# A change to a kernel

A Trainium2 kernel in raw Bass. Each change is traced through the code before it is run; then its result is given, and at the end why.

## The inputs

From the reference program:

~~~python
kernel_name = 'mk_seq_postln_d1_jaxref_r8_44db34'
~~~

The reference program's inputs, by name, type and shape:

~~~text
L0_attn_hidden_states: float32 [2, 1024, 512]
L0_attn_up_w: float32 [128, 512]
L0_attn_gate_w: float32 [128, 512]
L0_attn_local_point: float32 [128]
L0_attn_local_approx_output: float32 [512, 128]
L0_attn_fuse_weight: float32 [512, 128, 6]
L0_attn_discount_factor: float32 [6]
L0_attn_ffn_gate_w: float32 [1248, 512]
L0_attn_ffn_up_w: float32 [1248, 512]
L0_attn_ffn_down_w: float32 [512, 1248]
L0_ffn_c1_w: float32 [16, 512]
L0_ffn_c2_w: float32 [1792, 16]
L0_ffn_w1: float32 [1792, 512]
L0_ffn_w2t: float32 [1792, 512]
~~~

## The kernel

This version passes the check below. Parts that the changes do not touch are left out, as marked.

~~~python
from contextlib import ExitStack, contextmanager
import concourse.bass as bass
from concourse import mybir
F32 = mybir.dt.float32
F16 = mybir.dt.float16
BF16 = mybir.dt.bfloat16
I32 = mybir.dt.int32
U8 = mybir.dt.uint8
ALU = mybir.AluOpType
ACT = mybir.ActivationFunctionType
AX = mybir.AxisListType
ABSMAX = bass.bass_isa.ReduceOp.absmax
P = 128
TOKENS, H, S, G = 2048, 512, 128, 6
F1, F2, RANK, SPARSITY = 1248, 1792, 16, 32
THD, EPS = 2.5, 1e-5
KC = H // P
GT = 512
GROUPS = TOKENS // GT
TPG = GT // P
C1 = -(-F1 // P)
C2 = F2 // P
U1, U2 = C1 // 2, C2 // 2
BLOCKS = F2 // SPARSITY
COPIES = P // RANK
# ... lines 26 to 29 left out
W2_SLOT, W1_SLOT = 2 * H, 3 * H
W2_AT = 0
AUX_AT = W2_AT + C2 * W2_SLOT
# ... lines 33 to 49 stand in the diff
        self.engine, self.sem, self.base, self.n = engine, sem, 0, 0
    def did(self, instruction):
        instruction.then_inc(self.sem, 1)
        self.n += 1
    def settle(self):
        self.engine.wait_ge(self.sem, self.base + self.n)
    @contextmanager
    def loop(self, start, end, per):
        base, n = self.base, self.n
# ... lines 59 to 62 left out
        self.base, self.n = base, n + (end - start) * per
def program(nc, x, x_t, ug_t, point, discount, fuse_t, w1_all, c1_rep, c2_rep, w2_all, consts, out):
    ctx = ExitStack()
    with ctx:
        def sb(name, shape, dt):
            return ctx.enter_context(nc.sbuf_tensor(name, shape, dt))
        def sem(name):
            return ctx.enter_context(nc.semaphore(name))
        big = sb("big", [P, 2 * BIG_WORDS], F16)
        big16, big32 = big[:, :], big[:, :].bitcast(F32)
        rows = sb("rows", [P, GROUPS * TPG, H], F32)
        xs = sb("xs", [P, GROUPS * 2 * KC * GT], F16)
        work = sb("work", [P, 2 * 3072], F16)
        work32 = work[:, :].bitcast(F32)
        c2_stack = sb("c2_stack", [P, F2], BF16)
        c1_parts = sb("c1_parts", [P, 2 * KC * P], F16)
        const_sb = sb("const_sb", [P, CONST_COLS], F32)
        ident16 = sb("ident16", [P, P], F16)
        rev16 = sb("rev16", [P, SPARSITY], F16)
        winner = sb("winner", [P, GROUPS * TPG, BLOCKS], U8)
# ... lines 83 to 91 stand in the diff
        w_max, w_exp, w_scale, w_inv = sc[:, 28:30], sc[:, 30:32], sc[:, 32:34], sc[:, 34:36]
        gate_out, up_out, down_out = sc[:, 36:40], sc[:, 40:44], sc[:, 44:48]
        spare, hid_out = sc[:, 48:52], sc[:, 52:53]
        factor = sc[:, 53:53 + G]
        c1_part, c1_all, c1_exp, c1_scale, c1_inv = [sc[:, i:i + 1] for i in range(59, 64)]
# ... lines 97 to 109 stand in the diff
            at = 2 * W1_AT + k * 2 * H + part * H
            return lambda a, n: big16[:, bass.ds(s * (2 * W1_SLOT) + (at + a), n)]
        def w2_part(c, k, part):
            at = 2 * W2_AT + k * 2 * H + part * H
            return lambda a, n: big16[:, bass.ds(c * (2 * W2_SLOT) + (at + a), n)]
        def x_part16(g, part, kc, a=0, n=GT):
            return xs[:, bass.ds(g * (2 * KC * GT) + ((part * KC + kc) * GT + a), n)]
# ... lines 117 to 126 stand in the diff
        z_rest = words(a32 + H, P)
        z_hi = big16[:, a16 + 256:a16 + 384].bitcast(BF16)
        z_mid = big16[:, a16 + 384:a16 + 512].bitcast(BF16)
        z_stack = big16[:, a16 + 512:a16 + 640].bitcast(BF16)
# ... lines 131 to 133 left out
        lower16 = words(a32 + H + 1248, P // 2).bitcast(BF16)
# ... lines 135 to 139 left out
        pa, pb, pick_a, pick_b = bank("pa"), bank("pb"), bank("pick_a"), bank("pick_b")
        acc = [bank(f"acc{t}") for t in range(TPG)]
        pick_bank = [pick_a, pick_b]
        fuse_in = [sem(f"fuse_in{i}") for i in range(3)]
        vectors_in, small_in, c2_in = sem("vectors_in"), sem("small_in"), sem("c2_in")
        first_in = [sem(f"first_in{kc}") for kc in range(KC)]
        xt_in = [sem("xt_in0"), sem("xt_in1")]
        rows_in = [sem(f"rows_in{g}") for g in range(GROUPS)]
        w1_in = [sem("w1_in0"), sem("w1_in1")]
# ... lines 149 to 175 stand in the diff
        @block.sync
        def _(sp):
            for kc in range(KC):
                sp.dma_start(ug[:, kc * 2 * S:(kc + 1) * 2 * S], ug_t[:, kc * 2 * S:(kc + 1) * 2 * S]).then_inc(first_in[kc], 16)
                sp.dma_start(xt[0][:, kc * GT:(kc + 1) * GT], x_t[:, kc, 0:GT]).then_inc(first_in[kc], 16)
            def load_xt(g):
                sp.dma_start(xt[g % 2].rearrange("p (k t) -> p k t", k=KC),
                             x_t[:, :, g * GT:(g + 1) * GT]).then_inc(xt_in[g % 2], 16)
            def load_rows(g):
                sp.dma_start(rows[:, g * TPG:(g + 1) * TPG, :],
# ... lines 186 to 198 stand in the diff
                load_rows(1 + i)
                g = 2 + i
                sp.wait_ge(delta_pre_ready, g - 1)
                sp.wait_ge(xlo_ready, g - 1)
# ... lines 203 to 220 left out
        def _(pe):
# ... lines 222 to 228 left out
            def second_product(pair, j, weights, first, last, done=None, free=None):
                for t in range(TPG):
                    if free is not None:
                        pe.wait_ge(banks_added, free(t))
                    if t == 0 or free is not None:
                        apart(pe, tensor_passed)
                    for ap, wp in ((0, 0), (0, 1), (1, 0)):
                        mm = nc.tensor.matmul(acc[t][:, :], act_part(pair, j, ap, t * P, P), weights(wp)(0, H),
                                              start=(first and ap == wp), stop=(last and ap == 1))
# ... lines 238 to 268 stand in the diff
                for part in range(2):
                    for kc in range(KC):
                        mm = nc.tensor.transpose(dst[:, :].bitcast(F16)[:, part * H + kc * P:part * H + (kc + 1) * P],
                                                 x1_part[part][:, kc * P:(kc + 1) * P], ident16[:, :])
                mm.then_inc(x1t_ready, 1)
# ... lines 274 to 304 left out
            def down(g, u, kind, tile=None):
                before = g * U1 + u - 1
                for j in range(2):
# ... lines 308 to 311 left out
                    second_product(before, j, lambda part: w1_part(slot, 2, part), first, last,
                                   done=down_ready if last else None,
                                   free=(lambda t: added(1, g - 1, t)) if first else None)
                    if tile is not None:
                        if j == 0:
# ... lines 317 to 346 stand in the diff
                    c = (u - 1) * 2 + j if kind != "last" else C2 - 2 + j
                    pe.wait_ge(act_lo, N1 + before * 2 + j + 1)
                    first, last = kind == "first" and j == 0, kind == "last" and j == 1
# ... lines 350 to 404 left out
                    unit2(g, 3 * i + 2, z2(tile), none, s(tile, 0), "middle")
                    unit2(g, 3 * i + 3, s(tile, 1), none, s(tile, 2), "middle")
                    if i == 0:
                        unit2(g, 4, s(tile, 3), none, none, "middle")
# ... lines 409 to 419 left out
            for t in range(TPG):
                for j in range(2):
                    for ap, wp in ((0, 0), (0, 1), (1, 0)):
                        mm = nc.tensor.matmul(acc[t][:, :], act_part(before + GROUPS * U1, j, ap, t * P, P),
                                              w2_part(C2 - 2 + j, 1, wp)(0, H), start=False, stop=(j == 1 and ap == 1))
                mm.then_inc(sparse_ready, 1)
# ... lines 426 to 441 stand in the diff
                               scale=x_scale[:, bass.ds(g, 1)]).then_inc(xhi_ready, 1)
            def w1_high(d0, d1):
                for d in range(d0, d1):
                    s = C1 - 1 - d
                    for k in range(3):
                        if d:
# ... lines 448 to 464 stand in the diff
                    n = g * C1 + u * 2 + j
                    act.wait_ge(gate_ready, n + 1)
                    if not start:
                        act.wait_ge(act_lo, n - 1)
                    apart(act, act_passed)
                    act.activation(act32[j], pa[:, :], ACT.Silu, scale=gate_out[:, bass.ds(g, 1)]).then_inc(silu_ready, 1)
# ... lines 471 to 474 left out
                    act.activation(act_part(pair, j, 0), act32[j], ACT.Copy).then_inc(act_hi, 1)
                    if weights is not None and j == 0:
                        w2_high(weights, weights + 1)
                    if tile is not None:
                        if j == 0:
                            x1_high(tile)
# ... lines 481 to 487 stand in the diff
                act.activation(x1_part[0], rows[:, bass.ds(tile, 1), :].rearrange("p a m -> p (a m)"), ACT.Copy,
                               scale=X1_SCALE).then_inc(x1_hi, 1)
            def x1t_copy(g, t, src):
# ... lines 491 to 493 left out
                act.activation(dst[:, :, bass.ds(t * P, P)], src[:, :].bitcast(F16).rearrange("p (k t) -> p k t", k=2 * KC),
                               ACT.Copy).then_inc(x1t_copied, 1)
            def w2_high(c0, c1):
                act.wait_ge(w_scaled, 2)
                with act.Fori(c0, c1) as c:
                    for k in range(2):
                        act.wait_ge(w2_lo, c * 2 + (k + 1))
# ... lines 501 to 511 stand in the diff
                    swiglu(g, u, tile=g * TPG + u - (TPG + 1))
                swiglu(g + 1, 0)
            with act.Fori(1, U1) as u:
# ... lines 515 to 534 left out
                with act.Fori(0, U2) as u:
                    hidden(g, u)
        @block.gpsimd
# ... lines 538 to 555 stand in the diff
        @block.vector
        def _(dve):
            v = nc.vector
# ... lines 559 to 563 left out
            def power_scales(m, e, s, inv, signal):
                m, e, s, inv = (a.bitcast(I32) for a in (m, e, s, inv))
                step(v.tensor_scalar(e, m, 0x7F800000, None, ALU.bitwise_and))
                settle()
                step(v.tensor_scalar(e, e, float((127 - 40) << 23), float((127 + 40) << 23), ALU.max, ALU.min))
                settle()
                step(v.tensor_scalar(inv, e, float(-(TOP << 23)), None, ALU.add))
                v.tensor_scalar(s, e, -1.0, float((254 + TOP) << 23), ALU.mult, ALU.add).then_inc(signal, 1)
            def take_tile(tile, t, scalar):
                r = rows[:, bass.ds(tile, 1), :].rearrange("p a m -> p (a m)")
                v.scalar_tensor_tensor(out=r, in0=acc[t][:, :], scalar=scalar, in1=r,
                                       op0=ALU.mult, op1=ALU.add).then_inc(banks_added, 1)
# ... lines 576 to 597 stand in the diff
                v.tensor_reduce(w_part[:, col:col + 1], src[:, i * half:(i + 1) * half], axis=AX.X, op=ALU.max,
                                apply_absolute_value=True).then_inc(max_part, 1)
            def w1_low(d0, d1):
                for d in range(d0, d1):
                    s = C1 - 1 - d
                    for k in range(3):
                        dve.wait_ge(w1_hi, 3 * d + k + 1)
                        v.scalar_tensor_tensor(out=w1_part(s, k, 1)(0, H), in0=w1_raw[:, s * W1_SLOT + k * H:s * W1_SLOT + (k + 1) * H],
                                               scalar=w_scale[:, 0:1], in1=w1_part(s, k, 0)(0, H),
                                               op0=ALU.mult, op1=ALU.subtract).then_inc(w1_lo, 1)
            def scale_phase1():
                dve.wait_ge(max_ready, MAX_ORDER.index(("w", 1)) + 1)
                step(v.tensor_tensor(w_max[:, 0:1], w_all[:, 0:1], w_all[:, 1:2], ALU.max))
                settle()
                power_scales(w_max[:, 0:1], w_exp[:, 0:1], w_scale[:, 0:1], w_inv[:, 0:1], w_scaled)
            def scale_phase1_sums():
                dve.wait_ge(w_scaled, 1)
                dve.wait_ge(x_scaled, GROUPS)
                settle()
                step(v.tensor_scalar(gate_out, x_inv, w_inv[:, 0:1], None, ALU.mult))
                step(v.tensor_scalar(up_out, x_scale, w_scale[:, 0:1], 2.0 ** -59, ALU.mult, ALU.mult))
                settle()
                step(v.scalar_tensor_tensor(out=spare, in0=gate_out, scalar=2.0 ** 59, in1=gate_out, op0=ALU.mult, op1=ALU.mult))
# ... lines 621 to 682 stand in the diff
                dve.wait_ge(silu_ready, n + 1)
                v.scalar_tensor_tensor(out=act32[j], in0=pb[:, :], scalar=up_out[:, bass.ds(g, 1)], in1=act32[j],
                                       op0=ALU.mult, op1=ALU.mult).then_inc(swiglu_ready, 1)
# ... lines 686 to 722 left out
            def x1_low(tile):
                dve.wait_ge(x1_hi, tile + 1)
                v.scalar_tensor_tensor(out=x1_part[1], in0=rows[:, bass.ds(tile, 1), :].rearrange("p a m -> p (a m)"),
                                       scalar=X1_SCALE, in1=x1_part[0], op0=ALU.mult, op1=ALU.subtract).then_inc(x1_lo, 1)
            def stack_z(tile, src):
                dve.wait_ge(z_ready, tile + 1)
# ... lines 729 to 747 stand in the diff
                s = src[:, 0:PICK_COLS].rearrange("p (b j) -> p b j", j=SPARSITY)
                h = hit[b].rearrange("p (b j) -> p b j", j=SPARSITY)
# ... lines 750 to 759 left out
            def w2_low(c0, c1):
                dve.wait_ge(w_scaled, 2)
                with dve.Fori(c0, c1) as c:
                    for k in range(2):
                        dve.wait_ge(w2_hi, c * 2 + (k + 1))
# ... lines 765 to 792 stand in the diff
                swiglu(g, u, 0)
                pick(tile, 1, pick_b)
                if nxt is not None:
                    x1_low(nxt)
                pick(tile, 2, pick_a)
                swiglu(g, u, 1)
                pick(tile, 3, pick_b)
            TILE_STEPS = Z_STEPS + PICKS * PICK_STEPS
            def group1(g):
                moments(g - 1, 1)
                swiglu(g, 1, 0)
                normalise(g - 1, x1_ready)
                swiglu(g, 1, 1)
                x1_low(g * TPG - TPG)
                with steps.loop(2, U1, TILE_STEPS) as u:
                    unit1(g, u, (g - 1) * TPG + (u - 2), (g - 1) * TPG + (u - 1))
# ... lines 809 to 871 left out
def constants():
    import numpy as np
# ... lines 874 to 883 stand in the diff
           L0_ffn_c1_w, L0_ffn_c2_w, L0_ffn_w1, L0_ffn_w2t):
    import numpy as np
# ... lines 886 to 889 left out
    X = a(L0_attn_hidden_states).reshape(TOKENS, H)
# ... lines 891 to 897 left out
    down = padded(a(L0_attn_ffn_down_w), 1).T.reshape(C1, P, H).transpose(1, 0, 2)
    w1 = chunks_first(a(L0_ffn_w1)).reshape(P, C2, H)
    w2 = a(L0_ffn_w2t).reshape(C2, P, H).transpose(1, 0, 2)
    fuse = np.concatenate([a(L0_attn_local_approx_output)[:, :, None], a(L0_attn_fuse_weight)], axis=2)
# ... lines 902 to 911 left out
        "c2_rep": np.tile(a(L0_ffn_c2_w).T, (COPIES, 1)),
# ... lines 913 to 922 left out
~~~

## The check

Each version is built for the chip and then run in the instruction-level simulator with its race detector on. The run must end, and the outputs must be finite and agree with the reference within bounds. A version can fail by a data race, a semaphore race, a deadlock, NaN or inf, wrong values, a read of memory that it has not written, or a refusal by the build. The simulator fills memory that was never written with NaN and refuses most reads of bytes that still belong to an earlier tile.

## Change 1, to the kernel above

~~~diff
--- before.py
+++ after.py
@@ -33,17 +33,19 @@
 AUX_WORDS = 2048
 W1_AT = AUX_AT + AUX_WORDS
 BIG_WORDS = W1_AT + C1 * W1_SLOT
+TERMS = G + 1
+RING = 3
 XT_AT = W2_AT
 FUSE_AT = XT_AT + 2 * KC * GT
-UG_AT = FUSE_AT + (G + 1) * H
+UG_AT = FUSE_AT + (TERMS + 1) * H
 TERM_AT = UG_AT + KC * 2 * S
-DELTA_AT = TERM_AT + (G + 1) * GT
-assert DELTA_AT + 3 * GT <= AUX_AT
+assert TERM_AT + TERMS * GT <= W1_AT - W1_SLOT
 TOP = 13
 X1_SCALE = 2.0 ** 9
 HID_SCALE = 2.0 ** -17
-CONST_COLS = 6 + SPARSITY + P
-MAX_ORDER = [("x", 0), ("c1", 0), ("x", 1), ("w", 0), ("x", 2), ("w", 1), ("x", 3), ("w", 2)]
+CONST_COLS = 4 + SPARSITY + P
+MAX_ORDER = [("x", 0), ("t", 0), ("c1", 0), ("x", 1), ("t", 1), ("w", 0), ("x", 2), ("t", 2), ("w", 1), ("x", 3), ("t", 3),
+             ("w", 2)]
 LOWER = 2.0 ** 34
 class Steps:
     def __init__(self, engine, sem):
@@ -83,9 +85,10 @@
         point_sb = sb("point_sb", [P, 1], F32)
         disc_sb = sb("disc_sb", [P, G], F32)
         sc = sb("sc", [P, 64], F32)
-        small = sb("small", [P, 44], F32)
-        slice_mask = [const_sb[:, i:i + 1] for i in range(6)]
-        ident32 = const_sb[:, 6 + SPARSITY:6 + SPARSITY + P]
+        small = sb("small", [P, 88], F32)
+        z_later, z_last, c2_later, c2_last = [const_sb[:, i:i + 1] for i in range(4)]
+        rev32 = const_sb[:, 4:4 + SPARSITY]
+        ident32 = const_sb[:, 4 + SPARSITY:4 + SPARSITY + P]
         x_part, x_all = sc[:, 0:4], sc[:, 4:8]
         w_part, w_all = sc[:, 8:12], sc[:, 12:16]
         x_exp, x_scale, x_inv = sc[:, 16:20], sc[:, 20:24], sc[:, 24:28]
@@ -97,13 +100,24 @@
         stats = small[:, 0:24].rearrange("p (t s) -> p t s", t=TPG)
         mv = small[:, 24:32].rearrange("p (t s) -> p t s", t=TPG)
         ve, y, ya = small[:, 32:36], small[:, 36:40], small[:, 40:44]
+        t_part, t_all = small[:, 44:48], small[:, 48:52]
+        t_exp, t_scale, t_inv, t_in = small[:, 52:56], small[:, 56:60], small[:, 60:64], small[:, 64:68]
+        f_part, f_max, f_exp, f_scale, f_inv = small[:, 68:71], small[:, 71:72], small[:, 72:73], small[:, 73:74], small[:, 74:75]
+        fuse_scale = small[:, 75:75 + TERMS]
+        u_max, d_max, d_two, k_two, factor_max = [small[:, i:i + 1] for i in range(82, 87)]
         def words(at, n):
             return big32[:, at:at + n]
         xt = [words(XT_AT + i * KC * GT, KC * GT) for i in range(2)]
-        fuse = [words(FUSE_AT + m * H, H) for m in range(G + 1)]
+        fuse_raw = [words(FUSE_AT + (m + 1) * H, H) for m in range(TERMS)]
         ug = words(UG_AT, KC * 2 * S)
-        term = [words(TERM_AT + m * GT, GT) for m in range(G + 1)]
-        delta, keep, delta_keep = [words(DELTA_AT + i * GT, GT) for i in range(3)]
+        def fuse_part(m, part):
+            at = 2 * (FUSE_AT + m * H) + part * H
+            return big16[:, at:at + H]
+        def term_part(m, part, a=0, n=GT):
+            at = 2 * (TERM_AT + m * GT) + part * GT + a
+            return big16[:, at:at + n]
+        term = [work32[:, i * GT:(i + 1) * GT] for i in range(RING)]
+        delta, keep, delta_keep = [work32[:, (RING + i) * GT:(RING + i + 1) * GT] for i in range(3)]
         w1_raw = words(W1_AT - W1_SLOT, C1 * W1_SLOT)
         w2_raw = words(W2_AT + W2_SLOT, C2 * W2_SLOT)
         def w1_part(s, k, part):
@@ -117,10 +131,11 @@
         act32 = [work32[:, j * GT:(j + 1) * GT] for j in range(2)]
         def act_part(pair, j, part, a=0, n=GT):
             return work[:, bass.ds((pair % 2) * (4 * GT) + (4 * GT + (2 * j + part) * GT + a), n)]
-        c2_raw = work32[:, 0:F2]
-        c2_round = work[:, 2 * F2:3 * F2].bitcast(BF16)
-        assert 3 * F2 <= 6144
-        c1_raw = xs[:, (GROUPS - 1) * 2 * KC * GT:(GROUPS - 1) * 2 * KC * GT + 2 * KC * P].bitcast(F32)
+        def spare_x(g, a, n):
+            return xs[:, g * 2 * KC * GT + a:g * 2 * KC * GT + a + n]
+        c2_raw = spare_x(GROUPS - 2, 0, 2 * F2).bitcast(F32)
+        c1_raw = spare_x(GROUPS - 1, 0, 2 * KC * P).bitcast(F32)
+        c2_round = spare_x(GROUPS - 1, 2 * KC * P, F2).bitcast(BF16)
         a32 = AUX_AT
         x1_part = [big16[:, 2 * a32 + i * H:2 * a32 + (i + 1) * H] for i in range(2)]
         a16 = 2 * (a32 + H)
@@ -149,27 +164,37 @@
         w2_in = [sem("w2_in0"), sem("w2_in1")]
         out_done = sem("out_done")
         u_ready, delta_pre_ready, taylor_ready = sem("u_ready"), sem("delta_pre_ready"), sem("taylor_ready")
+        term_used = sem("term_used")
         gate_ready, up_ready, down_ready = sem("gate_ready"), sem("up_ready"), sem("down_ready")
         x1t_ready, z_ready, score_ready = sem("x1t_ready"), sem("z_ready"), sem("score_ready")
         hid_ready, sparse_ready = sem("hid_ready"), sem("sparse_ready")
-        factor_ready, fuse_scaled, u_copied, xhi_ready = sem("factor_ready"), sem("fuse_scaled"), sem("u_copied"), sem("xhi_ready")
+        factor_ready, fuse_hi, u_copied, xhi_ready = sem("factor_ready"), sem("fuse_hi"), sem("u_copied"), sem("xhi_ready")
+        term_hi, c2_cast = sem("term_hi"), sem("c2_cast")
         silu_ready, act_hi = sem("silu_ready"), sem("act_hi")
         w1_hi, w2_hi = sem("w1_hi"), sem("w2_hi")
         x1_hi, x1t_copied, c1_hi = sem("x1_hi"), sem("x1t_copied"), sem("c1_hi")
-        act_lo, max_ready = sem("act_lo"), sem("max_ready")
+        act_lo, max_ready, term_lo = sem("act_lo"), sem("max_ready"), sem("term_lo")
         vstep = sem("vstep")
         delta_ready, terms_ready, banks_added = sem("delta_ready"), sem("terms_ready"), sem("banks_added")
+        u_measured, term_scaled, fuse_scaled, fuse_lo, c2_rest = [
+            sem(n) for n in ("u_measured", "term_scaled", "fuse_scaled", "fuse_lo", "c2_rest")]
         max_part, x_scaled, w_scaled, xlo_ready = sem("max_part"), sem("x_scaled"), sem("w_scaled"), sem("xlo_ready")
         w1_lo, w2_lo, swiglu_ready = sem("w1_lo"), sem("w2_lo"), sem("swiglu_ready")
         x1_ready, x1_lo, z_stacked, score_used = sem("x1_ready"), sem("x1_lo"), sem("z_stacked"), sem("score_used")
         c1_scaled, c1_lo = sem("c1_scaled"), sem("c1_lo")
+        f_scaled, t_scaled = sem("f_scaled"), sem("t_scaled")
         c2_stacked, mask_ready, rows_out = sem("c2_stacked"), sem("mask_ready"), sem("rows_out")
-        W2_UNIT, W2_FIRST = 5, 2
-        W1_EARLY = 3
+        W2_UNIT, W2_FIRST = 6, 2
+        W1_EARLY, W1_UNIT = 4, 2
         N1 = GROUPS * C1
         def added(phase, g, t):
             return TPG * (1 + GROUPS * phase) + TPG * g + (t + 1)
         act_passed, vector_passed, tensor_passed = sem("act_passed"), sem("vector_passed"), sem("tensor_passed")
+        FUSE_LOADS = ((0, 2), (2, 4), (4, TERMS))
+        def u_bank(g):
+            return (pa, pick_a)[g % 2]
+        def delta_bank(g):
+            return (pb, pick_b)[g % 2]
         def apart(engine, passed):
             engine.sem_inc(passed, 1)
         block = ctx.enter_context(nc.Block())
@@ -186,13 +211,13 @@
                              x[g * GT:(g + 1) * GT, :].rearrange("(t p) m -> p t m", p=P)).then_inc(rows_in[g], 16)
             for dst, src in ((point_sb[:, :], point), (disc_sb[:, :], discount)):
                 sp.dma_start(dst, src).then_inc(vectors_in, 16)
-            for i, (m0, m1) in enumerate(((0, 1), (1, 4), (4, G + 1))):
-                sp.dma_start(words(FUSE_AT + m0 * H, (m1 - m0) * H), fuse_t[:, m0 * H:m1 * H]).then_inc(fuse_in[i], 16)
+            for i, (m0, m1) in enumerate(FUSE_LOADS):
+                sp.dma_start(words(FUSE_AT + (m0 + 1) * H, (m1 - m0) * H), fuse_t[:, m0 * H:m1 * H]).then_inc(fuse_in[i], 16)
+            load_xt(1)
             for dst, src in ((const_sb[:, :], consts), (c1_raw, c1_rep)):
                 sp.dma_start(dst, src).then_inc(small_in, 16)
-            load_xt(1)
+            sp.dma_start(c2_raw, c2_rep).then_inc(c2_in, 16)
             load_rows(0)
-            sp.dma_start(c2_raw, c2_rep).then_inc(c2_in, 16)
             half = C1 // 2 * W1_SLOT
             for i in range(2):
                 sp.dma_start(w1_raw[:, i * half:(i + 1) * half], w1_all[:, i * half:(i + 1) * half]).then_inc(w1_in[i], 16)
@@ -238,31 +263,39 @@
                     if done is not None:
                         mm.then_inc(done, 1)
             ug_v = ug.rearrange("p (k s) -> p k s", k=KC)
-            def phase0(g, i):
-                for dst, col, done in ((pa, 0, u_ready), (pb, S, delta_pre_ready)):
+            def up_and_delta(g):
+                if g:
+                    pe.wait_ge(xt_in[g % 2], (g + 1) // 2 * 16)
+                if g >= 2:
+                    pe.wait_ge(u_copied, g - 1)
+                    pe.wait_ge(delta_ready, g - 1)
+                for dst, col, done in ((u_bank(g), 0, u_ready), (delta_bank(g), S, delta_pre_ready)):
                     for kc in range(KC):
                         if g == 0 and col == 0:
                             pe.wait_ge(first_in[kc], 32)
-                        mm = nc.tensor.matmul(dst[:, :], ug_v[:, kc, col:col + S], xt[i][:, kc * GT:(kc + 1) * GT],
+                        mm = nc.tensor.matmul(dst[:, :], ug_v[:, kc, col:col + S], xt[g % 2][:, kc * GT:(kc + 1) * GT],
                                               start=(kc == 0), stop=(kc == KC - 1))
                     mm.then_inc(done, 1)
-                for m in range(G + 1):
-                    if m == 0:
-                        pe.wait_ge(u_copied, g + 1)
-                        pe.wait_ge(fuse_in[0], 16)
-                        pe.wait_ge(banks_added, g * TPG + TPG)
-                    else:
-                        pe.wait_ge(terms_ready, g * G + m)
-                        pe.wait_ge(fuse_scaled, m)
+            def taylor(g):
+                for m in range(TERMS):
+                    pe.wait_ge(term_lo, g * TERMS + m + 1)
+                    if g == 0:
+                        pe.wait_ge(fuse_lo, m + 1)
                     for t in range(TPG):
-                        mm = nc.tensor.matmul(acc[t][:, :], term[m][:, t * P:(t + 1) * P], fuse[m],
-                                              start=(m == 0), stop=(m == G))
+                        if m == 0:
+                            pe.wait_ge(banks_added, g * TPG + t + 1)
+                        for tp, fp in ((0, 0), (0, 1), (1, 0)):
+                            mm = nc.tensor.matmul(acc[t][:, :], term_part(m, tp, t * P, P), fuse_part(m, fp),
+                                                  start=(m == 0 and tp == fp), stop=(m == G and tp == 1))
                         if m == G:
                             mm.then_inc(taylor_ready, 1)
+                    if m < G:
+                        mm.then_inc(term_used, 1)
+            up_and_delta(0)
             for g in range(GROUPS):
-                if g:
-                    pe.wait_ge(xt_in[g % 2], (g + 1) // 2 * 16)
-                phase0(g, g % 2)
+                if g + 1 < GROUPS:
+                    up_and_delta(g + 1)
+                taylor(g)
             def transposes(tile, dst, free):
                 pe.wait_ge(x1_lo, tile + 1)
                 pe.wait_ge(score_used, free)
@@ -317,30 +350,34 @@
                             transposes(tile, pick_a, tile * PICKS + 3)
                         else:
                             z_product(tile, g - 1, u - 1, pick_b, tile * PICKS + 4)
-            pe.wait_ge(xlo_ready, GROUPS)
-            pe.wait_ge(c1_lo, 1)
-            pe.wait_ge(c2_stacked, 1)
-            pe.wait_ge(banks_added, added(0, GROUPS - 1, TPG - 1))
-            pe.wait_ge(w1_lo, 3 * 2)
-            pe.wait_ge(u_copied, GROUPS)
-            pe.wait_ge(delta_ready, GROUPS)
-            unit1(0, 0, start=True)
-            pe.wait_ge(w1_lo, 3 * C1)
-            def group1(g, picks):
-                t = (lambda u: (g - 1) * TPG + (u - 1)) if picks else (lambda u: None)
+            def group1(g):
+                def t(u):
+                    return (g - 1) * TPG + (u - 1)
                 unit1(g, 1)
                 down(g, 1, "first", t(1))
                 with pe.Fori(2, U1) as u:
                     unit1(g, u, t(u - 1))
                     down(g, u, "middle", t(u))
-            group1(0, False)
+            pe.wait_ge(xlo_ready, 1)
+            pe.wait_ge(u_copied, GROUPS)
+            pe.wait_ge(delta_ready, GROUPS)
+            for u in range(U1):
+                pe.wait_ge(w1_lo, 3 * 2 * (u + 1))
+                unit1(0, u, start=(u == 0))
+                if u == 1:
+                    pe.wait_ge(banks_added, added(0, GROUPS - 1, TPG - 1))
+                if u:
+                    down(0, u, "first" if u == 1 else "middle")
+            pe.wait_ge(c1_lo, 1)
+            pe.wait_ge(c2_stacked, 1)
+            pe.wait_ge(xlo_ready, GROUPS)
             unit1(1, 0)
             down(1, 0, "last")
             with pe.Fori(1, GROUPS - 1) as g:
-                group1(g, True)
+                group1(g)
                 unit1(g + 1, 0, g * TPG - 1)
                 down(g + 1, 0, "last")
-            group1(GROUPS - 1, True)
+            group1(GROUPS - 1)
             def second2(g, u, kind, after_first):
                 before = g * U2 + u - 1
                 for j in range(2):
@@ -426,16 +463,30 @@
         @block.scalar
         def _(act):
             act.wait_ge(vectors_in, 16 * 2)
-            def copy_u(g):
+            act.activation(factor, disc_sb[:, :], ACT.Exp, scale=-1.0).then_inc(factor_ready, 1)
+            def fuse_high(m):
+                if m:
+                    act.wait_ge(fuse_lo, m)
+                act.activation(fuse_part(m, 0), fuse_raw[m], ACT.Copy, scale=fuse_scale[:, m:m + 1]).then_inc(fuse_hi, 1)
+            def terms_high(g):
                 act.wait_ge(u_ready, g + 1)
-                act.activation(term[0], pa[:, :], ACT.Copy).then_inc(u_copied, 1)
-            act.activation(factor, disc_sb[:, :], ACT.Exp, scale=-1.0).then_inc(factor_ready, 1)
-            act.wait_ge(factor_ready, 1)
-            for m in range(1, G + 1):
-                act.wait_ge(fuse_in[1 + (m > 3)], 16)
-                if m == 3:
-                    copy_u(0)
-                act.activation(fuse[m], fuse[m], ACT.Copy, scale=factor[:, m - 1:m]).then_inc(fuse_scaled, 1)
+                act.wait_ge(term_scaled, g + 1)
+                if g:
+                    act.wait_ge(term_lo, g * TERMS + 1 - RING)
+                act.activation(term[g * TERMS % RING], u_bank(g)[:, :], ACT.Copy, scale=t_in[:, g:g + 1]).then_inc(u_copied, 1)
+                for m in range(TERMS):
+                    n = g * TERMS + m
+                    if m:
+                        act.wait_ge(terms_ready, g * G + m)
+                    else:
+                        act.wait_ge(u_copied, g + 1)
+                    if g and m < G:
+                        act.wait_ge(term_used, (g - 1) * G + m + 1)
+                    elif g:
+                        act.wait_ge(taylor_ready, g * TPG)
+                    act.activation(term_part(m, 0), term[n % RING], ACT.Copy).then_inc(term_hi, 1)
+                    if g == 0:
+                        fuse_high(m)
             def x_hi(g, i):
                 act.wait_ge(x_scaled, g + 1)
                 act.activation(xs[:, bass.ds(g * (2 * KC * GT), KC * GT)], xt[i], ACT.Copy,
@@ -448,17 +499,21 @@
                             act.wait_ge(w1_lo, 3 * (d - 1) + k + 1)
                         act.activation(w1_part(s, k, 0)(0, H), w1_raw[:, s * W1_SLOT + k * H:s * W1_SLOT + (k + 1) * H],
                                        ACT.Copy, scale=w_scale[:, 0:1]).then_inc(w1_hi, 1)
+            act.wait_ge(fuse_scaled, 1)
             for g in range(GROUPS):
-                if g:
-                    copy_u(g)
-                x_hi(g, g % 2)
+                terms_high(g)
                 if g == 0:
                     act.wait_ge(c1_scaled, 1)
                     act.activation(c1_parts[:, 0:KC * P], c1_raw, ACT.Copy, scale=c1_scale).then_inc(c1_hi, 1)
-                if g == 2:
-                    act.wait_ge(w_scaled, 1)
-                    w1_high(0, W1_EARLY)
-            w1_high(W1_EARLY, C1)
+                    act.wait_ge(c2_in, 16)
+                    act.activation(c2_round, c2_raw, ACT.Copy).then_inc(c2_cast, 1)
+                    act.wait_ge(c2_rest, 1)
+                    act.activation(c2_round, c2_raw, ACT.Copy).then_inc(c2_cast, 1)
+                if g >= 2:
+                    act.wait_ge(c2_stacked, 1)
+                x_hi(g, g % 2)
+            act.wait_ge(w_scaled, 1)
+            w1_high(0, W1_EARLY)
             def swiglu(g, u, start=False, tile=None, weights=None):
                 pair = g * U1 + u
                 for j in range(2):
@@ -481,7 +536,7 @@
                         else:
                             x1t_copy(g - 1, u - 1, pick_a)
                 if weights is not None:
-                    w2_high(weights + W2_FIRST, min(weights + W2_UNIT, C2))
+                    w2_high(weights + W2_FIRST, W2_UNIT if weights == 0 else C2)
             def x1_high(tile):
                 act.wait_ge(x1_ready, tile + 1)
                 apart(act, act_passed)
@@ -501,11 +556,11 @@
                         apart(act, act_passed)
                         act.activation(w2_part(c, k, 0)(0, H), big32[:, bass.ds(c * W2_SLOT + (W2_AT + W2_SLOT + k * H), H)],
                                        ACT.Copy, scale=w_scale[:, 1:2]).then_inc(w2_hi, 1)
-            swiglu(0, 0, start=True)
-            with act.Fori(1, 3) as u:
-                swiglu(0, u)
-            for i in range(3):
-                swiglu((3 + i) // U1, (3 + i) % U1, weights=i * W2_UNIT)
+            for u in range(U1):
+                swiglu(0, u, start=(u == 0), weights=0 if u == U1 - 1 else None)
+                if u < 3:
+                    w1_high(W1_EARLY + u * W1_UNIT, W1_EARLY + (u + 1) * W1_UNIT)
+            swiglu(1, 0, weights=W2_UNIT)
             act.wait_ge(w2_lo, 2 * C2 + 2)
             with act.Fori(1, GROUPS - 1) as g:
                 with act.Fori(1, U1) as u:
@@ -538,18 +593,25 @@
         def _(pool):
             def reduce_max(i):
                 what, col = MAX_ORDER[i]
-                part, whole = {"x": (x_part, x_all), "w": (w_part, w_all), "c1": (c1_part, c1_all)}[what]
+                part, whole = {"x": (x_part, x_all), "t": (t_part, t_all), "w": (w_part, w_all), "c1": (c1_part, c1_all)}[what]
                 pool.wait_ge(max_part, i + 1)
                 nc.gpsimd.partition_all_reduce(whole[:, col:col + 1], part[:, col:col + 1], P, ABSMAX).then_inc(max_ready, 1)
             def low(pair, j, n):
                 pool.wait_ge(act_hi, n + 1)
                 nc.gpsimd.tensor_tensor(act_part(pair, j, 1), act32[j], act_part(pair, j, 0), ALU.subtract).then_inc(act_lo, 1)
-            for i in range(7):
+            def terms_low(g):
+                for m in range(TERMS):
+                    n = g * TERMS + m
+                    pool.wait_ge(term_hi, n + 1)
+                    nc.gpsimd.tensor_tensor(term_part(m, 1), term[n % RING], term_part(m, 0), ALU.subtract).then_inc(term_lo, 1)
+            for i in range(len(MAX_ORDER) - 1):
                 reduce_max(i)
+                if MAX_ORDER[i][0] == "t":
+                    terms_low(MAX_ORDER[i][1])
             with pool.Fori(0, 3) as u:
                 for j in range(2):
                     low(u, j, u * 2 + j)
-            reduce_max(7)
+            reduce_max(len(MAX_ORDER) - 1)
             with pool.Fori(3, GROUPS * (U1 + U2)) as u:
                 for j in range(2):
                     low(u, j, u * 2 + j)
@@ -576,22 +638,14 @@
             def small_constants():
                 dve.wait_ge(small_in, 16 * 2)
                 step(v.tensor_copy(ident16[:, :], ident32))
-                step(v.tensor_copy(rev16[:, :], const_sb[:, 6:6 + SPARSITY]))
+                step(v.tensor_copy(rev16[:, :], rev32))
             def stack_c2():
-                dve.wait_ge(c2_in, 16)
-                for i in range(3):
-                    step(v.tensor_copy(c2_round, c2_raw))
-                    settle()
-                    if i == 0:
-                        step(v.tensor_scalar(c2_stack[:, :], c2_round, slice_mask[3], None, ALU.mult))
-                    else:
-                        ins = v.scalar_tensor_tensor(out=c2_stack[:, :], in0=c2_round, scalar=slice_mask[3 + i],
-                                                     in1=c2_stack[:, :], op0=ALU.mult, op1=ALU.add)
-                        step(ins) if i == 1 else ins.then_inc(c2_stacked, 1)
-                    if i < 2:
-                        step(v.tensor_tensor(c2_raw, c2_raw, c2_round, ALU.subtract))
-                        settle()
-                dve.wait_ge(c2_stacked, 1)
+                dve.wait_ge(c2_cast, 1)
+                v.scalar_tensor_tensor(out=c2_raw, in0=c2_round, scalar=c2_later, in1=c2_raw,
+                                       op0=ALU.mult, op1=ALU.add).then_inc(c2_rest, 1)
+                dve.wait_ge(c2_cast, 2)
+                v.scalar_tensor_tensor(out=c2_stack[:, :], in0=c2_round, scalar=c2_last, in1=c2_raw,
+                                       op0=ALU.mult, op1=ALU.add).then_inc(c2_stacked, 1)
             def weights_max(i, src, halves, col):
                 dve.wait_ge(halves[i], 16)
                 half = src.shape[1] // 2
@@ -621,62 +675,128 @@
                 settle()
                 step(v.tensor_scalar(down_out, spare, w_inv[:, 0:1], None, ALU.mult))
                 settle()
-            for g in range(GROUPS):
-                i = g % 2
+            def fuse_max(i):
+                m0, m1 = FUSE_LOADS[i]
+                dve.wait_ge(fuse_in[i], 16)
+                step(v.tensor_reduce(f_part[:, i:i + 1], words(FUSE_AT + (m0 + 1) * H, (m1 - m0) * H), axis=AX.X, op=ALU.max,
+                                     apply_absolute_value=True))
+            def scale_fuse():
+                dve.wait_ge(factor_ready, 1)
+                step(v.tensor_reduce(factor_max, factor, axis=AX.X, op=ALU.max))
+                step(v.tensor_reduce(f_max, f_part, axis=AX.X, op=ALU.max))
+                settle()
+                step(v.scalar_tensor_tensor(out=f_max, in0=factor_max, scalar=1.0, in1=f_max, op0=ALU.max, op1=ALU.mult))
+                settle()
+                power_scales(f_max, f_exp, f_scale, f_inv, f_scaled)
+                dve.wait_ge(f_scaled, 1)
+                step(v.tensor_copy(fuse_scale[:, 0:1], f_scale))
+                v.tensor_scalar(fuse_scale[:, 1:TERMS], factor, f_scale, None, ALU.mult).then_inc(fuse_scaled, 1)
+            def x_max(g):
                 if g == 0:
                     for kc in range(KC):
                         dve.wait_ge(first_in[kc], 32)
                 else:
-                    dve.wait_ge(xt_in[i], 16 * ((g + 1) // 2))
-                v.tensor_reduce(x_part[:, g:g + 1], xt[i], axis=AX.X, op=ALU.max,
+                    dve.wait_ge(xt_in[g % 2], 16 * ((g + 1) // 2))
+                v.tensor_reduce(x_part[:, g:g + 1], xt[g % 2], axis=AX.X, op=ALU.max,
                                 apply_absolute_value=True).then_inc(max_part, 1)
+            def measure(g):
+                dve.wait_ge(u_ready, g + 1)
+                step(v.tensor_reduce(u_max, u_bank(g)[:, :], axis=AX.X, op=ALU.max, apply_absolute_value=True))
                 dve.wait_ge(vectors_in, 16 * 2)
                 dve.wait_ge(delta_pre_ready, g + 1)
-                v.tensor_scalar(delta, pb[:, :], point_sb[:, 0:1], None, ALU.subtract).then_inc(delta_ready, 1)
+                v.tensor_scalar(delta, delta_bank(g)[:, :], point_sb[:, 0:1], None, ALU.subtract).then_inc(delta_ready, 1)
                 dve.wait_ge(delta_ready, g + 1)
-                dve.wait_ge(u_copied, g + 1)
-                v.tensor_tensor(term[1], term[0], delta, ALU.mult).then_inc(terms_ready, 1)
+                step(v.tensor_reduce(d_max, delta, axis=AX.X, op=ALU.max, apply_absolute_value=True))
+            def bound_terms(g):
+                settle()
+                step(v.tensor_scalar(k_two, d_max, THD, 1.0, ALU.min, ALU.max))
+                step(v.tensor_tensor(d_two, d_max, d_max, ALU.mult))
+                settle()
+                step(v.tensor_tensor(k_two, k_two, k_two, ALU.mult))
+                step(v.tensor_tensor(d_two, d_two, d_two, ALU.mult))
+                settle()
+                step(v.scalar_tensor_tensor(out=d_two, in0=d_two, scalar=1.0, in1=k_two, op0=ALU.max, op1=ALU.mult))
+                settle()
+                step(v.scalar_tensor_tensor(out=d_two, in0=d_two, scalar=f_inv, in1=u_max, op0=ALU.mult, op1=ALU.mult))
+                settle()
+                v.tensor_copy(t_part[:, g:g + 1], d_two).then_inc(max_part, 1)
+            def scale_terms(g):
+                dve.wait_ge(max_ready, MAX_ORDER.index(("t", g)) + 1)
+                power_scales(t_all[:, g:g + 1], t_exp[:, g:g + 1], t_scale[:, g:g + 1], t_inv[:, g:g + 1], t_scaled)
+                dve.wait_ge(t_scaled, g + 1)
+                v.tensor_tensor(t_in[:, g:g + 1], t_scale[:, g:g + 1], f_inv, ALU.mult).then_inc(term_scaled, 1)
+            def keep_delta():
                 step(v.scalar_tensor_tensor(out=keep, in0=delta, scalar=-THD, in1=delta, op0=ALU.is_ge, op1=ALU.mult))
                 settle()
                 step(v.scalar_tensor_tensor(out=delta_keep, in0=delta, scalar=THD, in1=keep, op0=ALU.is_le, op1=ALU.mult))
-                for m in range(2, G + 1):
-                    dve.wait_ge(terms_ready, g * G + m - 1)
+            def make_terms(g):
+                for m in range(1, TERMS):
+                    n = g * TERMS + m
+                    if m == 1:
+                        dve.wait_ge(u_copied, g + 1)
+                    else:
+                        dve.wait_ge(terms_ready, g * G + m - 1)
+                    if n >= RING:
+                        dve.wait_ge(term_lo, n + 1 - RING)
                     if m == 5:
                         settle()
-                    v.tensor_tensor(term[m], term[m - 1], delta_keep if m == 5 else delta, ALU.mult).then_inc(terms_ready, 1)
-                    if m == 3:
-                        dve.wait_ge(max_ready, MAX_ORDER.index(("x", g)) + 1)
-                        power_scales(x_all[:, g:g + 1], x_exp[:, g:g + 1], x_scale[:, g:g + 1], x_inv[:, g:g + 1], x_scaled)
+                    v.tensor_tensor(term[n % RING], term[(n - 1) % RING], delta_keep if m >= 5 else delta,
+                                    ALU.mult).then_inc(terms_ready, 1)
+                    if g == 0:
+                        fuse_low(m - 1)
+                if g == 0:
+                    fuse_low(G)
+            def fuse_low(m):
+                dve.wait_ge(fuse_hi, m + 1)
+                v.scalar_tensor_tensor(out=fuse_part(m, 1), in0=fuse_raw[m], scalar=fuse_scale[:, m:m + 1], in1=fuse_part(m, 0),
+                                       op0=ALU.mult, op1=ALU.subtract).then_inc(fuse_lo, 1)
+            def x_low(g):
                 dve.wait_ge(xhi_ready, g + 1)
                 lo = xs[:, ((g * 2 + 1) * KC) * GT:((g * 2 + 2) * KC) * GT]
                 hi = xs[:, (g * 2 * KC) * GT:((g * 2 + 1) * KC) * GT]
-                v.scalar_tensor_tensor(out=lo, in0=xt[i], scalar=x_scale[:, g:g + 1], in1=hi,
+                v.scalar_tensor_tensor(out=lo, in0=xt[g % 2], scalar=x_scale[:, g:g + 1], in1=hi,
                                        op0=ALU.mult, op1=ALU.subtract).then_inc(xlo_ready, 1)
-                if g == 0:
-                    small_constants()
-                    v.tensor_reduce(c1_part, c1_raw, axis=AX.X, op=ALU.max, apply_absolute_value=True).then_inc(max_part, 1)
-                    dve.wait_ge(max_ready, 2)
-                    power_scales(c1_all, c1_exp, c1_scale, c1_inv, c1_scaled)
-                    dve.wait_ge(c1_hi, 1)
-                    v.scalar_tensor_tensor(out=c1_parts[:, KC * P:2 * KC * P], in0=c1_raw, scalar=c1_scale,
-                                           in1=c1_parts[:, 0:KC * P], op0=ALU.mult, op1=ALU.subtract).then_inc(c1_lo, 1)
-                if g == 1:
-                    stack_c2()
-                    weights_max(0, w1_raw, w1_in, 0)
-                if g == 2:
-                    weights_max(1, w1_raw, w1_in, 1)
-                    scale_phase1()
-                    w1_low(0, W1_EARLY)
-                if g == 3:
-                    scale_phase1_sums()
-                    w1_low(W1_EARLY, C1 - 1)
+            def prepare_c1():
+                v.tensor_reduce(c1_part, c1_raw, axis=AX.X, op=ALU.max, apply_absolute_value=True).then_inc(max_part, 1)
+                dve.wait_ge(max_ready, MAX_ORDER.index(("c1", 0)) + 1)
+                power_scales(c1_all, c1_exp, c1_scale, c1_inv, c1_scaled)
+                dve.wait_ge(c1_hi, 1)
+                v.scalar_tensor_tensor(out=c1_parts[:, KC * P:2 * KC * P], in0=c1_raw, scalar=c1_scale,
+                                       in1=c1_parts[:, 0:KC * P], op0=ALU.mult, op1=ALU.subtract).then_inc(c1_lo, 1)
+            def take_taylor(g):
                 dve.wait_ge(rows_in[g], 16)
                 for t in range(TPG):
                     dve.wait_ge(taylor_ready, g * TPG + t + 1)
-                    take_tile(g * TPG + t, t, 1.0)
-            w1_low(C1 - 1, C1)
-            dve.wait_ge(w1_lo, 3 * C1)
-            step(v.tensor_scalar(lower16, ident32, -LOWER, None, ALU.mult))
+                    take_tile(g * TPG + t, t, t_inv[:, g:g + 1])
+            for g in range(GROUPS):
+                x_max(g)
+                if g == 0:
+                    fuse_max(0)
+                measure(g)
+                if g == 0:
+                    fuse_max(1)
+                    fuse_max(2)
+                    scale_fuse()
+                bound_terms(g)
+                keep_delta()
+                scale_terms(g)
+                power_scales(x_all[:, g:g + 1], x_exp[:, g:g + 1], x_scale[:, g:g + 1], x_inv[:, g:g + 1], x_scaled)
+                make_terms(g)
+                if g == 0:
+                    small_constants()
+                    prepare_c1()
+                    stack_c2()
+                if g < 2:
+                    x_low(g)
+                if g:
+                    take_taylor(g - 1)
+                    if g < 3:
+                        weights_max(g - 1, w1_raw, w1_in, g - 1)
+                if g == 2:
+                    scale_phase1()
+            scale_phase1_sums()
+            w1_low(0, W1_EARLY)
+            take_taylor(GROUPS - 1)
             def swiglu(g, u, j):
                 n = g * C1 + u * 2 + j
                 dve.wait_ge(up_ready, n + 1)
@@ -729,19 +849,13 @@
                 z = src[:, 0:P]
                 step(v.tensor_copy(z_hi, z))
                 settle()
-                step(v.tensor_tensor(z_rest, z, z_hi, ALU.subtract))
+                step(v.scalar_tensor_tensor(out=z_rest, in0=z_hi, scalar=z_later, in1=z, op0=ALU.mult, op1=ALU.add))
                 settle()
                 step(v.tensor_copy(z_mid, z_rest))
                 settle()
-                step(v.tensor_tensor(z_rest, z_rest, z_mid, ALU.subtract))
-                settle()
-                step(v.tensor_scalar(z_stack, z_rest, slice_mask[2], None, ALU.mult))
-                settle()
-                step(v.scalar_tensor_tensor(out=z_stack, in0=z_mid, scalar=slice_mask[1], in1=z_stack, op0=ALU.mult, op1=ALU.add))
-                settle()
-                v.scalar_tensor_tensor(out=z_stack, in0=z_hi, scalar=slice_mask[0], in1=z_stack,
+                v.scalar_tensor_tensor(out=z_stack, in0=z_mid, scalar=z_last, in1=z_rest,
                                        op0=ALU.mult, op1=ALU.add).then_inc(z_stacked, 1)
-            Z_STEPS, PICK_STEPS = 6, 3
+            Z_STEPS, PICK_STEPS = 3, 3
             def pick(tile, k, src):
                 q = tile * PICKS + k
                 b = k % 2
@@ -765,28 +879,42 @@
                         v.scalar_tensor_tensor(out=w2_part(c, k, 1)(0, H), in0=big32[:, bass.ds(c * W2_SLOT + (W2_AT + W2_SLOT + k * H), H)],
                                                scalar=w_scale[:, 1:2], in1=w2_part(c, k, 0)(0, H),
                                                op0=ALU.mult, op1=ALU.subtract).then_inc(w2_lo, 1)
-            for u in range(3):
-                for j in range(2):
-                    swiglu(0, u, j)
-                    if u:
-                        i = 2 * (u - 1) + j
-                        dve.wait_ge(w2_in[u - 1], 16)
-                        quarter = C2 * W2_SLOT // 4
-                        step(v.tensor_reduce(x_part[:, i:i + 1], w2_raw[:, i * quarter:(i + 1) * quarter], axis=AX.X,
-                                             op=ALU.max, apply_absolute_value=True))
-            settle()
-            v.tensor_reduce(w_part[:, 2:3], x_part, axis=AX.X, op=ALU.max).then_inc(max_part, 1)
-            dve.wait_ge(max_ready, len(MAX_ORDER))
-            power_scales(w_all[:, 2:3], w_exp[:, 1:2], w_scale[:, 1:2], w_inv[:, 1:2], w_scaled)
-            settle()
-            step(v.scalar_tensor_tensor(out=hid_out, in0=w_inv[:, 1:2], scalar=2.0 ** 8, in1=w_inv[:, 1:2],
-                                        op0=ALU.mult, op1=ALU.mult))
-            for i in range(3):
-                g, u, c = (3 + i) // U1, (3 + i) % U1, i * W2_UNIT
-                swiglu(g, u, 0)
-                w2_low(c, c + W2_FIRST)
-                swiglu(g, u, 1)
-                w2_low(c + W2_FIRST, min(c + W2_UNIT, C2))
+            def w2_max(i):
+                dve.wait_ge(w2_in[i // 2], 16)
+                quarter = C2 * W2_SLOT // 4
+                step(v.tensor_reduce(x_part[:, i:i + 1], w2_raw[:, i * quarter:(i + 1) * quarter], axis=AX.X,
+                                     op=ALU.max, apply_absolute_value=True))
+            def scale_phase2():
+                settle()
+                v.tensor_reduce(w_part[:, 2:3], x_part, axis=AX.X, op=ALU.max).then_inc(max_part, 1)
+                dve.wait_ge(max_ready, len(MAX_ORDER))
+                power_scales(w_all[:, 2:3], w_exp[:, 1:2], w_scale[:, 1:2], w_inv[:, 1:2], w_scaled)
+                settle()
+                dve.wait_ge(w_scaled, 2)
+                step(v.scalar_tensor_tensor(out=hid_out, in0=w_inv[:, 1:2], scalar=2.0 ** 8, in1=w_inv[:, 1:2],
+                                            op0=ALU.mult, op1=ALU.mult))
+            for u in range(U1):
+                c = (u - (U1 - 1)) * W2_UNIT
+                swiglu(0, u, 0)
+                if u == U1 - 1:
+                    w2_low(c, c + W2_FIRST)
+                swiglu(0, u, 1)
+                if u == 0:
+                    x_low(2)
+                    x_low(3)
+                if u < 3:
+                    w1_low(W1_EARLY + u * W1_UNIT, W1_EARLY + (u + 1) * W1_UNIT)
+                if u in (2, 3):
+                    w2_max(2 * u - 4)
+                    w2_max(2 * u - 3)
+                if u == 3:
+                    scale_phase2()
+                if u == U1 - 1:
+                    w2_low(c + W2_FIRST, c + W2_UNIT)
+            swiglu(1, 0, 0)
+            w2_low(W2_UNIT, W2_UNIT + W2_FIRST)
+            swiglu(1, 0, 1)
+            w2_low(W2_UNIT + W2_FIRST, C2)
             def unit1(g, u, tile, nxt=None):
                 stack_z(tile, pick_b)
                 pick(tile, 0, pick_a)
@@ -874,10 +1002,11 @@
     c = np.zeros((P, CONST_COLS), np.float32)
     for p in range(P):
         piece = p // RANK
-        c[p, piece // 3] = 1
-        c[p, 3 + piece % 3] = 1
-    c[:, 6:6 + SPARSITY] = np.arange(SPARSITY, 0, -1)
-    c[:, 6 + SPARSITY:] = np.eye(P)
+        for at, cut in ((0, piece // 3), (2, piece % 3)):
+            c[p, at] = -1.0 if cut >= 1 else 0.0
+            c[p, at + 1] = -1.0 if cut == 2 else 0.0
+    c[:, 4:4 + SPARSITY] = np.arange(SPARSITY, 0, -1)
+    c[:, 4 + SPARSITY:] = np.eye(P)
     return c
 def kernel(L0_attn_hidden_states, L0_attn_up_w, L0_attn_gate_w, L0_attn_local_point, L0_attn_local_approx_output,
            L0_attn_fuse_weight, L0_attn_discount_factor, L0_attn_ffn_gate_w, L0_attn_ffn_up_w, L0_attn_ffn_down_w,
~~~

### Trace

**1. Hunks in order.**
- Constants: `TERMS=7`, `RING=3`, a new map of `big`, `CONST_COLS`, twelve entries in `MAX_ORDER`.
- Tensors: `small` has 88 columns; there are four mask columns, fuse and term scales, `fuse_part`, `term_part`, and `term`/`delta` move into `work32`.
- `c2_raw` and `c2_round` move into `xs` groups 2 and 3.
- Semaphores: `term_used`, `fuse_hi`, `term_hi`, `term_lo`, `c2_cast`, `c2_rest`, `f_scaled`, `t_scaled` and others. `W2_UNIT=6`, `W1_EARLY=4`, `W1_UNIT=2`. `u_bank` and `delta_bank` alternate.
- Sync: load order changes.
- PE: `up_and_delta` and `taylor` replace `phase0`; group 0 of phase 1 is unrolled.
- ACT: `fuse_high`, `terms_high`, c2 casts, and w1 split over units.
- Pool: `terms_low`.
- DVE: a new `stack_c2`, fuse and term scaling, new loops, a removed tail of the w1 block, a shorter `stack_z`, w2 rescheduled.
- Host: mask constants.

**2. Map of `big`, in words.** `AUX_AT`=14336 and `W1_AT`=16384. `xt` is 0..4096, fuse 4096..8192, `ug` 8192..9216, terms 9216..12800. `w1_raw` starts at 14848, so the new assertion holds. `w2_raw` is 1024..15360. Its load waits are in left-out lines.

**3. Fuse in place.** `fuse_part(m)` covers the bytes of raw m-1. ACT waits `fuse_lo` m before part m, and DVE produces `fuse_lo` m from raw m-1. Part 0 lands in the free slot. `fuse_max(0..2)` reads everything before `fuse_scaled`. Closed by `act.wait_ge(fuse_lo, m)`.

**4. Term ring.** n=3 goes to slot 0 and waits `term_lo` 1, when pool has finished n=0. Group 1 writes n=7 in slot 1 after `term_lo` 5 (n=4). DVE's read of term 4 is covered because ACT has already met `terms_ready` 6. Group 3 writes n=21 in slot 0 after `term_lo` 19 (n=18). `term_part` m is rewritten after `term_used` (g-1)*6+m+1, or `taylor_ready` 4g for m=6. Every overwrite has its wait.

**5. Can phase 0 deadlock?** PE runs up 0, up 1, taylor 0, up 2, taylor 1, up 3, taylor 2, taylor 3.
- Up 2 needs `xt_in[0]` 16, which needs `xlo_ready` 1, and `x_low(0)` sits in DVE's g=0.
- Up 3 needs `xt_in[1]` 32, hence `xlo_ready` 2. `x_low(1)` waits `xhi_ready` 2, after `terms_high(1)`, which needs only taylor 0.
- Taylor g waits `banks_added` 4g+t+1. `added(0,3,3)`=20 implies four initial increments in unseen lines; with them taylor 1 waits for take 0.

No cycle appears.

**6. Order of maxima.** DVE signals x0, t0, c1, x1, t1, w0, x2, t2, w1, x3, t3, w2. That equals `MAX_ORDER`. Pool runs `terms_low(g)` after each t, and DVE waits on it only after `scale_terms`. The counts agree.

**7. c2 in `xs`.** ACT casts; DVE forms `c2_rest`; ACT casts again; DVE writes `c2_stack`. `x_hi(2)` and `x_hi(3)` wait `c2_stacked`, and `c1_raw` was last read earlier on DVE. The masks 0/-1 give high, middle or low by cut. `stack_z` does the same with three `step` calls, matching `Z_STEPS`=3.

**8. `work` handed to phase 1.** `act32` covers `term[0]` and `term[1]`; `act_part` covers `term[2]` and the deltas. ACT's first Silu waits `gate_ready`. PE issues that matmul after taylor 3, which waited `term_lo` 28. Banks `pa`/`pb` are released by `u_copied` and `delta_ready` at 4. Closed.

**9. w1 in pieces.** ACT and DVE both do d 0..4, then 4..6, 6..8 and 8..10 after u=0, 1, 2. PE waits 6(u+1), so 30 at u=4. The slot choice in `unit1` is left out; the old wait of 6 before unit 0 agrees with this order. DVE reaches `w1_lo` 30 before `w2_max(0)` at u=2.

**10. w2 and pool.** Pool handles pairs 0..2, giving `act_lo` 6, then waits for maximum 12. DVE sends it after `swiglu(0,3,1)`. ACT's n=7 needs `act_lo` 6, which is met. The w2 pieces 0..2, 2..6, 6..8 and 8..14 match on both engines.

**11. What went with the removed block?** The old DVE tail was `w1_low(C1 - 1, C1)`, `dve.wait_ge(w1_lo, 3 * C1)` and `step(v.tensor_scalar(lower16, ident32, -LOWER, None, ALU.mult))`. The w1 work is replaced. Is `lower16` written anywhere in the added lines? The added `small_constants` writes only `ident16` and `rev16`; the phase-1 loop, `scale_phase2` and the `w2_low` calls do not name it. Its definition remains: `words(a32 + H + 1248, P // 2)`, words 16096..16160. Unchanged left-out lines hold its readers; a second writer there would have made the removed line pointless.

**12. What do those bytes hold?** They lie in `w1_raw` slot 0 (14848..16384), at column offset 1248, in the k=2 piece. `w2_raw` ends at 15360, and w1 parts start at 16384. The w1 DMA therefore wrote them with fp32 weights, so this is not never-written memory. Read as bf16, each word's low half is essentially random mantissa bits; its eight exponent bits are all ones about once in 256. With 64 words on up to 128 partitions, some thirty elements are NaN or inf.

**13. Effect.** The name and value, -2^34 on a diagonal, suggest a matmul operand that lowers something. NaN or inf times a zero is NaN, so NaN would appear from its first use. The finite elements would also spoil values. The exact reader is left out.

**14. Weighing.** Synchronisation traced clean where printed. The lost initialisation of `lower16` acts on every schedule. Its first symptom is expected to be NaN; finite wrong values are the next likeliest. A never-written report is less likely, since the w1 load covers the bytes.

Verdict before the run: it produces NaN or inf (chance of passing: 7 in 100).

### Result

The version was refused by the build.

~~~text
AssertionError: ran out of SBUF while allocating tensor small (dt.float32[128, 88]); need 352B, have 192B (base=229152, top=229344)
  line 1049, in kernel: program(nc, *args)
  line 88, in program: small = sb("small", [P, 88], F32)
  line 70, in sb: return ctx.enter_context(nc.sbuf_tensor(name, shape, dt))
~~~

## Trying a fix

The build stops while placing `small`: its 88 float32 columns need 352B and only 192B are left (base=229152, top=229344), so 160B are missing. Change 1 set this off by widening `small` from 44 columns, 176B, to 88; narrowing `CONST_COLS` by two saves only 8B. The 43 new columns serve phase 0 alone: the last reader is `take_taylor(GROUPS - 1)`, through `t_inv`. A repair can give them existing bytes that stay free until then. Words 12800 to 14848 of `big`, between the terms and `w1_raw`, are such bytes. The build error also hides the fault of steps 11 and 12: `lower16` lost its only printed write. It has to return once raw slot 0 of w1 has been read, after `w1_lo` 30.

~~~diff
--- before.py
+++ after.py
@@ -40,5 +40,7 @@
 UG_AT = FUSE_AT + (TERMS + 1) * H
 TERM_AT = UG_AT + KC * 2 * S
-assert TERM_AT + TERMS * GT <= W1_AT - W1_SLOT
+EARLY_AT = TERM_AT + TERMS * GT
+EARLY_COLS = 43
+assert EARLY_AT + EARLY_COLS <= W1_AT - W1_SLOT
 TOP = 13
 X1_SCALE = 2.0 ** 9
@@ -86,5 +88,5 @@
         disc_sb = sb("disc_sb", [P, G], F32)
         sc = sb("sc", [P, 64], F32)
-        small = sb("small", [P, 88], F32)
+        small = sb("small", [P, 44], F32)
         z_later, z_last, c2_later, c2_last = [const_sb[:, i:i + 1] for i in range(4)]
         rev32 = const_sb[:, 4:4 + SPARSITY]
@@ -101,11 +103,13 @@
         mv = small[:, 24:32].rearrange("p (t s) -> p t s", t=TPG)
         ve, y, ya = small[:, 32:36], small[:, 36:40], small[:, 40:44]
-        t_part, t_all = small[:, 44:48], small[:, 48:52]
-        t_exp, t_scale, t_inv, t_in = small[:, 52:56], small[:, 56:60], small[:, 60:64], small[:, 64:68]
-        f_part, f_max, f_exp, f_scale, f_inv = small[:, 68:71], small[:, 71:72], small[:, 72:73], small[:, 73:74], small[:, 74:75]
-        fuse_scale = small[:, 75:75 + TERMS]
-        u_max, d_max, d_two, k_two, factor_max = [small[:, i:i + 1] for i in range(82, 87)]
         def words(at, n):
             return big32[:, at:at + n]
+        def early(a, b):
+            return words(EARLY_AT + a, b - a)
+        t_part, t_all = early(0, 4), early(4, 8)
+        t_exp, t_scale, t_inv, t_in = early(8, 12), early(12, 16), early(16, 20), early(20, 24)
+        f_part, f_max, f_exp, f_scale, f_inv = early(24, 27), early(27, 28), early(28, 29), early(29, 30), early(30, 31)
+        fuse_scale = early(31, 31 + TERMS)
+        u_max, d_max, d_two, k_two, factor_max = [early(i, i + 1) for i in range(38, 43)]
         xt = [words(XT_AT + i * KC * GT, KC * GT) for i in range(2)]
         fuse_raw = [words(FUSE_AT + (m + 1) * H, H) for m in range(TERMS)]
@@ -905,4 +909,7 @@
                 if u < 3:
                     w1_low(W1_EARLY + u * W1_UNIT, W1_EARLY + (u + 1) * W1_UNIT)
+                if u == 2:
+                    dve.wait_ge(w1_lo, 3 * C1)
+                    step(v.tensor_scalar(lower16, ident32, -LOWER, None, ALU.mult))
                 if u in (2, 3):
                     w2_max(2 * u - 4)
~~~

`small` is back at 176B, which fits in 192B, and the 43 columns end at word 12843, below 14848. The new risk is the w2 load, whose second half likely covers them. It also overwrites raw slot 0 of w1, so it likely waits for `w1_lo` 30, which comes after the last `take_taylor`. `lower16` is written before the settle in `scale_phase2`. Phase 0 has never run past this build error, so a race or wrong values may still show. Chance of passing: 66 in 100.

The patched version failed with a data race.

~~~text
RaceCondition: Single-core race (core 0)
READ(big) without proper synchronization with prior op WRITE(big) which is DVE instruction #6, but this READ is only synchronized with DVE instructions through #4.
Prior Instruction I-6657 : DVE TensorReduce wait:S[fuse_in1]>=16 out=[dt.float32@big_set+12825:[[31744, 128], [1, 1]]] in=[dt.float32@big_set+5632:[[31744, 128], [1, 1024]]] op=AluOpType.max axis=AxisListType.X apply_absolute_value=True  update:S[vstep]++1
Current Instruction I-6662 : DVE TensorReduce out=[dt.float32@big_set+12827:[[31744, 128], [1, 1]]] in=[dt.float32@big_set+12824:[[31744, 128], [1, 3]]] op=AluOpType.max axis=AxisListType.X  update:S[vstep]++1
~~~

### A second try, on top of the first

The first fault is gone: the kernel is allocated and simulated, and another fault that the build error hid now shows. In `scale_fuse`, I-6662 is `step(v.tensor_reduce(f_max, f_part, ...))`. It reads words 12824 to 12827 of `big`, the three columns of `f_part`. I-6657 is `fuse_max(1)`, which waits for `fuse_in1` and writes word 12825 as DVE instruction #6. DVE is synchronized only through #4, and `fuse_max(2)` after it is uncovered as well. All three maxima are counted on `vstep`, but the first `settle()` stands after the reduce. Change 1 wrote it so; the columns would race in `small` too. A repair has to put a covering wait, such as one for `vstep`, or an explicit drain between the last `fuse_max` and the reduce. One `settle()` at the head of `scale_fuse` covers every `f_part` column.

~~~diff
--- before.py
+++ after.py
@@ -686,4 +686,5 @@
                                      apply_absolute_value=True))
             def scale_fuse():
+                settle()
                 dve.wait_ge(factor_ready, 1)
                 step(v.tensor_reduce(factor_max, factor, axis=AX.X, op=ALU.max))
~~~

The added wait counts every `step` issued so far, so all three `f_part` writes have landed before the reduce, and no count changes. The later reads in `scale_fuse`, `bound_terms`, `scale_terms`, `make_terms`, `prepare_c1` and `stack_c2` each have a wait or a settle on their way. What remains open is a hazard against left-out lines, chiefly the w2 load over the scratch columns and the reader of `lower16`. Chance of passing: 72 in 100.

The patched version passed the check.

The run confirms that allocation, ordering and values pass together; the patched version was not run on a chip. The patch cures the overflow and the missing wait. It keeps everything the change set out to do; the scratch columns merely use idle words of `big`. That these stay free until the w2 load was a guess at left-out waits, now passed by the race detector. The restored `lower16` write was not tested alone. A `settle()` directly before the reduce into `f_max` would also do.

## Why change 1 failed

Every `sb` tensor must fit below `top`; the rule comes from the message. Before the change, `small` took 176 bytes and fitted in what was left.

The second fault has its own rule: on one engine, a read of bytes that an earlier instruction wrote needs a wait that covers that write, or an explicit drain between the two. The Trainium skill's Vector engine page says the DRAIN does not make such a read safe. Before the change neither `f_part` nor its reduce existed.

On a chip. The build refuses this version, so no program exists and nothing reaches a chip.

The trace in hindsight. Step 1 wrote that `small` has 88 columns and never priced it. Step 2 totalled only the inside of `big`. No step added the tensors, so a fit was assumed. The printed tensors before `small` sum to 212588 bytes; with the skill's 16 KiB descriptor scratch and 352 for `small` that is 229324, which is 52 bytes under 224 KiB before any rounding. That margin called for an exact count.

Steps 11 to 13 found a separate gap: the only printed writer of `lower16` is gone. The patched version restores it at u=2, after `dve.wait_ge(w1_lo, 3 * C1)`. The NaN forecast was never tested, because no run had the overflow cured and that write still missing.

Step 14's "Synchronisation traced clean where printed" was too broad, as the second run showed. Step 3 covered only reads of the raw fuse words, not the reads of the three maxima taken from them; `factor_ready` belongs to ACT and orders none of those writes. The skill also reports that one intervening Vector instruction removed the stale read in its measurements, and the reduce into `factor_max` stands between. The race is therefore a missing wait and not a shown wrong value.

To carry over. When a change enlarges even a small SBUF tensor in a kernel whose large buffers nearly fill 224 KiB, add every tensor in bytes together with the 16 KiB scratch before tracing any ordering. Treat a margin of tens of bytes as undecided. Then check each new value for a wait that covers its write before its read, on the same engine too.
